# A change to a kernel

A Trainium2 kernel in raw Bass. Each change is traced through the code before it is run; then its result is given, and at the end why.

## The inputs

From the reference program:

~~~python
kernel_name = 'mk_xattn_ffn_d1_seqx_r8_70bb96'
~~~

The reference program's inputs, by name, type and shape:

~~~text
x: float32 [64, 128, 128]
ctx_768: float32 [64, 77, 96]
L0_xattn_wq: float32 [128, 128]
L0_xattn_bq: float32 [128]
L0_xattn_wk: float32 [96, 128]
L0_xattn_bk: float32 [128]
L0_xattn_wv: float32 [96, 128]
L0_xattn_bv: float32 [128]
L0_xattn_wo: float32 [128, 128]
L0_xattn_bo: float32 [128]
L0_ffn_gate_w: float32 [64, 128]
L0_ffn_gate_bias: float32 [64]
L0_ffn_Wg: float32 [64, 88, 128]
L0_ffn_Wu: float32 [64, 88, 128]
L0_ffn_Wd: float32 [64, 128, 88]
L0_ffn_Sg: float32 [176, 128]
L0_ffn_Su: float32 [176, 128]
L0_ffn_Sd: float32 [128, 176]
~~~

## The kernel

This version passes the check below. Parts that the changes do not touch are left out, as marked.

~~~python
from contextlib import ExitStack
import concourse.bass as bass
from concourse import mybir
F32 = mybir.dt.float32
BF16 = mybir.dt.bfloat16
I32 = mybir.dt.int32
ALU = mybir.AluOpType
ACT = mybir.ActivationFunctionType
X = mybir.AxisListType.X
P = 128
NT = 64
D = 128
DC = 96
SK = 77
NH, DH = 16, 8
QH = 4
G = 4
NG = NT // G
E, I = 64, 88
EG = 8
TOPG = 4
K = 8
ROUTED_SCALE = 2.5
EPS = 1e-5
GUESS = float(0x5F3759DF)
HALVES = 2
HG = NG // HALVES
HT = NT * P // HALVES
CAP = HT + P
BT = HT * K // P + E
DUMMY = BT - HT * K // P
XROWS = E * CAP + DUMMY * P
RW = D + K + 1
TOKENS = NT * P
BG = BT // G
STEPS = HALVES * BG // NG
RING = 5
TC = BT // E
WG1 = I + 1
WGU = 2 * I + 1
FAR = 1.0e6
TAKEN = -3.0e38
def moe_block(nc, x, ctxt, wq, bq, wk, bk, wv, bv, wo, bo, gatet, gbias, wgt, wut, wdt, sgt, sut, sdt, out):
    ctx = ExitStack()
    with ctx:
        def sb(name, shape, dt=F32):
            return ctx.enter_context(nc.sbuf_tensor(name, shape, dt))
        def sem(name):
            return ctx.enter_context(nc.semaphore(name))
        routed_rows = [nc.dram_tensor(f"routed_rows{h}", [XROWS, RW], F32, kind="Internal").ap()
                       for h in range(HALVES)]
        normed_t = nc.dram_tensor("normed_t", [NG * P, G * P], F32, kind="Internal").ap()
        expert_out = nc.dram_tensor("expert_out", [TOKENS * K, D], F32, kind="Internal").ap()
# ... lines 54 to 57 left out
        wo_sb = sb("wo_sb", [P, D])
        bo_sb = sb("bo_sb", [1, D])
# ... lines 60 to 66 left out
        ident = sb("ident", [P, P])
        upper = sb("upper", [P, P], BF16)
        ones_bf = sb("ones_bf", [P, P], BF16)
        ones_row = sb("ones_row", [1, P])
        head_bd = sb("head_bd", [P, NH])
        head_mask = sb("head_mask", [P, QH])
        before = sb("before", [P, EG, EG])
# ... lines 74 to 78 left out
        pad_rows = sb("pad_rows", [P, RW])
# ... lines 80 to 86 left out
        pad_row = sb("pad_row", [1, HALVES * E], I32)
        SCW = NH * SK
# ... lines 89 to 97 left out
        shifted = carve(SCW)
        probs = carve(SCW)
        probs_t = carve(NH * P)
# ... lines 101 to 122 left out
        row_max = sb("row_max", [P, 2, 2, QH])
        rden = sb("rden", [P, NH])
        ao = sb("ao", [P, D])
        ao_t = sb("ao_t", [P, P])
# ... lines 127 to 160 left out
        banks = ctx.enter_context(nc.psum_tensor("banks", [P, 8, 512], F32))
        T = [banks[:, 4, :], banks[:, 5, :]]
        M0 = banks[:, 6, :]
        M1 = banks[:, 7, :]
        PX, PH, PY = banks[:, 4, :], banks[:, 5, :], banks[:, 2, :]
        PG = banks[:, 0:2, 0:2 * WGU].rearrange("p b (u w) -> p b u w", w=WGU)
        SHG, SHU, SHO = banks[:, 3, :], banks[:, 6, :], banks[:, 7, :]
        sh_x = sb("sh_x", [P, G * P])
# ... lines 169 to 176 left out
        s_scat = [sem(f"s_scat{i}") for i in range(2)]
        s_pad = sem("s_pad")
        s_norm = [sem(f"s_norm{i}") for i in range(2)]
# ... lines 180 to 193 left out
        p_pt = sem("p_pt")
        p_pv = sem("p_pv")
        p_aot = sem("p_aot")
        p_proj = sem("p_proj")
# ... lines 198 to 209 left out
        a_v = sem("a_v")
        a_exp = sem("a_exp")
        a_pt = sem("a_pt")
        a_aot = sem("a_aot")
        a_xn2t = sem("a_xn2t")
        a_es = sem("a_es")
# ... lines 216 to 223 left out
        d_res = sem("d_res")
        d_xn2 = sem("d_xn2")
        d_chosen = sem("d_chosen")
        d_slots = sem("d_slots")
        d_tab = sem("d_tab")
        d_tabe = sem("d_tabe")
# ... lines 230 to 234 left out
        def wait(eng, s, value):
            if not (isinstance(value, int) and value <= 0):
                eng.wait_ge(s, value)
        def read_four(eng, words, at, top):
            return nc.values_load_multi_w_load_instructions(
                words[0:1, bass.ds(at, G)], engines=[eng], min_val=0, max_val=top,
                skip_runtime_bounds_check_because="the table is worked out within these bounds")[1]
        def scores_view(h):
            return banks[:, 2 * h:2 * h + 2, 0:QH * SK].rearrange("p b (j k) -> p b j k", k=SK)
        def half_view(t, h):
            return t[:, h * SCW // 2:(h + 1) * SCW // 2].rearrange("p (b j k) -> p b j k", b=2, k=SK)
        block = ctx.enter_context(nc.Block())
        @block.sync
        def _(sp):
# ... lines 249 to 253 left out
            def load_ctx(i2, p):
                g = 2 * i2 + p
                wait(sp, p_v, g - 1)
                sp.dma_start(ctx_sb[p][0:DC, :], ctxt[:, bass.ds(g * (G * SK), G * SK)]).then_inc(s_ctx[p], 16)
# ... lines 258 to 264 left out
            for h in range(HALVES):
                sp.dma_start(routed_rows[h][E * CAP:XROWS, :].rearrange("(r p) w -> p r w", p=P),
                             pad_rows[:, :].rearrange("p (a w) -> p a w", a=1).to_broadcast([P, DUMMY, RW])
                             ).then_inc(s_pad, 16)
            def pads(h):
                sp.wait_ge(d_tabe, 2 * h + 2)
                with sp.Fori(0, E // G) as i:
                    ends = read_four(mybir.EngineType.SP, pad_row, i * G + h * E, E * CAP - P)
                    for u in range(G):
                        sp.dma_start(routed_rows[h][bass.ds(ends[u], P), :], pad_rows[:, :]).then_inc(s_pad, 16)
            with sp.Fori(1, HG // 2 + 1) as i2:
                load_ctx(i2, 0)
                load_ctx(i2, 1)
            pads(0)
            with sp.Fori(HG // 2 + 1, NG // 2) as i2:
                load_ctx(i2, 0)
                load_ctx(i2, 1)
            def load_shared(i):
                wait(sp, p_shgu, 2 * i)
                sp.dma_start(sh_x[:, :], normed_t[bass.ds(i * P, P), :]).then_inc(s_shx, 16)
            def load_rows(h, i, q):
                j = STEPS * i + q
                r = q % RING
                if not (isinstance(i, int) and j < RING):
                    sp.wait_ge(d_by, j - (RING - 1))
                    sp.wait_ge(p_bx, j - (RING - 1))
                first_rows = read_four(mybir.EngineType.SP, tile_row, j * G, XROWS - P)
                for u in range(G):
                    sp.dma_start(rin[r][:, u, :], routed_rows[h][bass.ds(first_rows[u], P), :]
                                 ).then_inc(s_rin[r], 16)
            sp.wait_ge(d_slots, HG + 2)
            sp.wait_ge(s_pad, 16 * (HALVES + E))
            sp.wait_ge(d_res, NT)
            for p in range(2):
                sp.wait_ge(s_norm[p], 16 * NG // 2)
            load_shared(0)
            for q in range(STEPS):
                load_rows(0, 0, q)
            with sp.Fori(1, NG // 2) as i:
                load_shared(i)
                for q in range(STEPS):
                    load_rows(0, i, q)
            pads(1)
            for p in range(2):
                sp.wait_ge(s_scat[p], 16 * G * K * NG // 2)
            sp.wait_ge(s_pad, 16 * (HALVES + 2 * E))
            with sp.Fori(NG // 2, NG) as i:
                load_shared(i)
# ... lines 313 to 328 left out
        def _(pool):
# ... lines 330 to 351 left out
            def scatter(h, i2, p):
                pool.wait_ge(d_slots, 2 * i2 + (p + 1))
                pool.sem_inc(g_turn, 1)
                for u in range(G):
                    for k in range(K):
                        nc.gpsimd.indirect_dma_start(
                            out=routed_rows[h], out_offset=bass.IndirectOffsetOnAxis(ap=slots[p][:, u, k:k + 1], axis=0),
                            in_=rows[p][:, u, :], in_offset=None).then_inc(s_scat[p], 16)
            for h in range(HALVES):
                with pool.Fori(h * HG // 2, (h + 1) * HG // 2) as i2:
                    scatter(h, i2, 0)
                    scatter(h, i2, 1)
# ... lines 364 to 374 left out
        def _(act):
# ... lines 376 to 379 left out
            act.dma_start(wo_sb[:, :], wo).then_inc(s_w, 16)
            act.dma_start(bo_sb[:, :], bo.rearrange("(a n) -> a n", a=1)).then_inc(s_w, 16)
            act.dma_start(gate_sb[:, :], gatet).then_inc(s_w, 16)
            act.dma_start(gbias_sb[:, :], gbias.rearrange("(a n) -> a n", a=1).to_broadcast([P, E])).then_inc(s_w, 16)
            act.dma_start(sg_w[:, :], sgt).then_inc(s_wexp, 16)
            act.dma_start(su_w[:, :], sut).then_inc(s_wexp, 16)
            act.dma_start(sd_w[:, :, :], sdt.rearrange("(a i) d -> i a d", i=I)).then_inc(s_wexp, 16)
            def prep_q(gp, p):
                act.wait_ge(p_tr1, gp + 1)
                nc.scalar.activation(xn_t[:, :], M0, ACT.Copy).then_inc(a_xnt, 1)
                act.wait_ge(p_q, gp + 1)
                nc.scalar.activation(q_t[p], M0, ACT.Identity, bias=bq_sb[:, 0:1]).then_inc(a_q, 1)
            def prep_v(gp, p):
                act.wait_ge(p_v, gp + 1)
                if isinstance(gp, int) and gp < 2:
                    act.wait_ge(s_vinit, 1)
                dst = v_aug[p][:, :].rearrange("k (n c) -> k n c", c=DH + 1)[:, :, 0:DH]
                nc.scalar.activation(dst, M0[0:SK, :].rearrange("k (n c) -> k n c", c=DH), ACT.Copy).then_inc(a_v, 1)
            def rest(t):
                for i in range(4):
                    act.wait_ge(p_pt, 4 * t + (i + 1))
                    nc.scalar.activation(probs_t[0:SK, i * 512:(i + 1) * 512], T[i % 2][0:SK, :],
                                         ACT.Copy).then_inc(a_pt, 1)
            def exp(t, h):
                act.wait_ge(d_sub, 2 * t + (h + 1))
                nc.scalar.activation(probs[:, h * SCW // 2:(h + 1) * SCW // 2],
                                     shifted[:, h * SCW // 2:(h + 1) * SCW // 2], ACT.Exp,
                                     scale=float(DH) ** -0.5).then_inc(a_exp, 1)
            def attn_t(t):
                act.wait_ge(p_aot, t + 1)
                nc.scalar.activation(ao_t[:, :], M1[:, 0:P], ACT.Copy).then_inc(a_aot, 1)
            def route(g, i2, p):
                act.wait_ge(p_tr2, g + 1)
                wait(act, s_norm[p], 16 * i2)
                nc.scalar.activation(xn2_t[p][:, :], M0, ACT.Copy).then_inc(a_xn2t, 1)
                act.wait_ge(p_logit, g + 1)
                nc.scalar.activation(es[:, :, :], M0[:, 0:G * E].rearrange("p (u e) -> p u e", e=E), ACT.Exp,
                                     scale=-1.0).then_inc(a_es, 1)
                act.wait_ge(a_xn2t, g + 1)
                act.dma_start(normed_t[bass.ds(g * P, P), :], xn2_t[p][:, :]).then_inc(s_norm[p], 16)
            def step(i2, p, first=False, last=False):
                g = 2 * i2 + p
                for u in range(G):
                    t = G * g + u
                    if not (first and u == 0):
                        rest(t - 1)
                    exp(t, 0)
                    if not (first and u == 0):
                        attn_t(t - 1)
                    exp(t, 1)
                    if u == 0 and not last:
                        prep_q(g + 1, 1 - p)
                    if u == 1 and not last:
                        prep_v(g + 1, 1 - p)
                    if u == 1 and not first:
                        route(g - 1, i2 - 1 + p, 1 - p)
            prep_q(0, 0)
            prep_v(0, 0)
            step(0, 0, first=True)
            step(0, 1)
            with act.Fori(1, NG // 2 - 1) as i2:
                step(i2, 0)
                step(i2, 1)
            step(NG // 2 - 1, 0)
            step(NG // 2 - 1, 1, last=True)
            rest(NT - 1)
            attn_t(NT - 1)
            route(NG - 1, NG // 2 - 1, 1)
            def front(j, p):
                act.wait_ge(p_bx, j + 1)
                nc.scalar.activation(b_xt, PX, ACT.Copy).then_inc(a_bx, 1)
                act.wait_ge(p_bgu, j + 1)
                nc.scalar.activation(b_sig[p], PG[:, :, :, 0:WG1], ACT.Sigmoid).then_inc(a_bsig, 1)
            def expert_steps(i, last=False):
                for q in range(STEPS):
                    j = STEPS * i + q
# ... lines 456 to 483 left out
        def _(dve):
            v = nc.vector
            def drain():
                dve.drain()
            def norm(src_group, dst, st, m, r, ready):
                for u in range(G):
                    v.bn_stats(st[:, u, :], xres[:, bass.ds(src_group * (G * D) + u * D, D)])
                drain()
                for u in range(G):
                    v.bn_aggr(m[:, u, :], st[:, u, :])
                drain()
                v.tensor_scalar(var_eps[:, :], m[:, :, 1], EPS, None, ALU.add)
                v.tensor_scalar(var_half[:, :], m[:, :, 1], -0.5, -0.5 * EPS, ALU.mult, ALU.add)
                drain()
                v.tensor_scalar(guess[:, :], var_eps[:, :].bitcast(I32), 1, None, ALU.arith_shift_right)
                drain()
                v.tensor_scalar(r[:, :].bitcast(I32), guess[:, :], -1.0, GUESS, ALU.mult, ALU.add)
                drain()
                for _ in range(3):
                    v.tensor_tensor(square[:, :], r[:, :], r[:, :], ALU.mult)
                    drain()
                    v.tensor_tensor(square[:, :], square[:, :], var_half[:, :], ALU.mult)
                    drain()
                    v.scalar_tensor_tensor(out=r[:, :], in0=square[:, :], scalar=1.5, in1=r[:, :],
                                           op0=ALU.add, op1=ALU.mult)
                    drain()
                for u in range(G):
                    last = v.tensor_scalar(dst(u), xres[:, bass.ds(src_group * (G * D) + u * D, D)],
                                           m[:, u, 0:1], r[:, u:u + 1], ALU.subtract, ALU.mult)
                last.then_inc(ready, 1)
            def prep_norm(gp):
                wait(dve, p_tr1, gp)
                norm(gp, lambda u: xn[:, u * D:(u + 1) * D], stats, mv, rstd, d_xn)
            def prep_keys(gp, p):
                dve.wait_ge(p_k, gp + 1)
                v.tensor_tensor(
                    k_bd[p].rearrange("p (u j k) -> p u j k", u=G, j=QH),
                    M0[:, 0:G * SK].rearrange("p (u a k) -> p u a k", u=G, a=1).to_broadcast([P, G, QH, SK]),
                    head_mask[:, :].rearrange("p (a j b) -> p a j b", a=1, b=1).to_broadcast([P, G, QH, SK]),
                    ALU.mult).then_inc(d_bd, 1)
            def shift(t, h):
                dve.wait_ge(p_sc, 2 * t + (h + 1))
                v.tensor_reduce(row_max[:, h, :, :], scores_view(h), X, ALU.max)
                drain()
                wait(dve, a_exp, 2 * t + (h - 1))
                v.tensor_tensor(half_view(shifted, h), scores_view(h),
                                row_max[:, h, :, :].rearrange("p b (j a) -> p b j a", a=1).to_broadcast([P, 2, QH, SK]),
                                ALU.subtract).then_inc(d_sub, 1)
            def attn_norm(t):
                dve.wait_ge(p_pv, t + 1)
                pv = M1[:, 0:NH * (DH + 1)].rearrange("p (n c) -> p n c", c=DH + 1)
                v.reciprocal(rden[:, :], pv[:, :, DH])
                drain()
                v.tensor_tensor(ao[:, :].rearrange("p (n c) -> p n c", c=DH), pv[:, :, 0:DH],
                                rden[:, :].rearrange("p (n a) -> p n a", a=1).to_broadcast([P, NH, DH]),
                                ALU.mult).then_inc(d_ao, 1)
            def residual(t):
                dve.wait_ge(p_proj, t + 1)
                xt = xres[:, bass.ds(t * D, D)]
                v.tensor_tensor(xt, M1[:, P:2 * P], xt, ALU.add).then_inc(d_res, 1)
            def route_norm(g, i2, p):
                wait(dve, s_scat[p], 16 * G * K * i2)
                norm(g, lambda u: rows[p][:, u, 0:D], stats2, mv2, rstd2, d_xn2)
                v.tensor_copy(rows[p][:, :, D + K], tok8[:, bass.ds(g * G, G)])
            def route_groups(g):
                dve.wait_ge(a_es, g + 1)
                v.tensor_scalar(tmp[:, :, :], es[:, :, :], 1.0, None, ALU.add)
                drain()
# ... lines 552 to 594 left out
            def route_top(g):
                for u in range(G):
                    v.max(top8[:, u, :], masked[:, u, :])
                drain()
                for u in range(G):
                    v.match_replace(out=taken[:, u, :], in_to_replace=top8[:, u, :], in_values=masked[:, u, :],
                                    imm_value=TAKEN)
                drain()
                v.tensor_scalar(chosen[:, :, :], taken[:, :, :], TAKEN / 2, None, ALU.is_lt).then_inc(d_chosen, 1)
                drain()
                v.tensor_tensor(tmp[:, :, :], score[:, :, :], chosen[:, :, :], ALU.mult)
                drain()
                v.tensor_reduce(score_sum[:, bass.ds(g * G, G)], tmp[:, :, :], X, ALU.add)
            def route_slots(g, p):
                dve.wait_ge(p_rank, g + 1)
                rk = M0[:, 0:G * E].rearrange("p (u e) -> p u e", e=E)
                v.tensor_tensor(tmp2[:, :, :], rk,
                                base[:, :].rearrange("p (a e) -> p a e", a=1).to_broadcast([P, G, E]), ALU.add)
                drain()
                v.tensor_tensor(base[:, :], M0[:, G * E:G * E + E], base[:, :], ALU.add)
                v.tensor_tensor(tmp2[:, :, :], tmp2[:, :, :], chosen[:, :, :], ALU.mult)
                drain()
                for u in range(G):
                    v.max(rows[p][:, u, D:D + K], tmp2[:, u, :])
                drain()
                v.tensor_scalar(slots[p][:, :, :], rows[p][:, :, D:D + K], -1.0, None,
                                ALU.add).then_inc(d_slots, 1)
            def table(h):
# ... lines 623 to 659 left out
                v.tensor_scalar(own_key[E:P, span], M0[0:E, 0:BT], part1[E:P, 0:1], None, ALU.add)
                v.tensor_copy(tile_row[0:1, span], M0[0:1, 0:BT]).then_inc(d_tabe, 1)
                dve.wait_ge(p_tab, 2 * h + 2)
                v.tensor_copy(tile_exp[0:1, span], M0[0:1, 0:BT]).then_inc(d_tabe, 1)
            def step(i2, p, first=False, last=False, half=False):
                g = 2 * i2 + p
                for u in range(G):
                    t = G * g + u
                    shift(t, 0)
                    shift(t, 1)
                    if not (first and u == 0):
                        attn_norm(t - 1)
                    if u == 0 and not last:
                        prep_norm(g + 1)
                    if u == 1:
                        if not last:
                            prep_keys(g + 1, 1 - p)
                        if not first:
                            route_norm(g - 1, i2 - 1 + p, 1 - p)
                    if u == 2 and not first:
                        route_groups(g - 1)
                    if u == 3 and not first:
                        route_top(g - 1)
                    if not (first and u == 0):
                        residual(t - 1)
                    if u == 3 and not first:
                        route_slots(g - 1, 1 - p)
                if half:
                    table(0)
            v.memset(ones_bf[:, :], 1.0)
# ... lines 690 to 701 left out
            drain()
            dve.wait_ge(s_x, 16)
            prep_norm(0)
            prep_keys(0, 0)
            dve.wait_ge(s_xrest, 16)
            dve.wait_ge(s_w, 16 * 10)
            v.tensor_copy(wgu[:, :, I], gate_sb[:, :])
            step(0, 0, first=True)
            step(0, 1)
            with dve.Fori(1, HG // 2) as i2:
                step(i2, 0)
                step(i2, 1)
            step(HG // 2, 0, half=True)
            step(HG // 2, 1)
            with dve.Fori(HG // 2 + 1, NG // 2 - 1) as i2:
                step(i2, 0)
                step(i2, 1)
            step(NG // 2 - 1, 0)
            step(NG // 2 - 1, 1, last=True)
            attn_norm(NT - 1)
            residual(NT - 1)
            drain()
            route_norm(NG - 1, NG // 2 - 1, 1)
            route_groups(NG - 1)
            route_top(NG - 1)
            route_slots(NG - 1, 1)
            table(1)
            v.tensor_scalar(out_scale[:, :], score_sum[:, :], 1e-20, None, ALU.add)
            drain()
            v.reciprocal(out_scale[:, :], out_scale[:, :])
# ... lines 732 to 783 left out
            with dve.Fori(0, NG) as i:
                for r in range(G):
# ... lines 786 to 789 left out
                    v.scalar_tensor_tensor(out=xt, in0=ao[:, :], scalar=out_scale[:, bass.ds(i * G + r, 1)], in1=xt,
                                           op0=ALU.mult, op1=ALU.add).then_inc(d_fin, 1)
                    drain()
        @block.tensor
        def _(pe):
            mm = nc.tensor.matmul
            def prep_q(gp, p):
                pe.wait_ge(d_xn, gp + 1)
                for u in range(G):
                    last = nc.tensor.transpose(M0[:, u * P:(u + 1) * P], xn[:, u * D:(u + 1) * D], ident[:, :])
                last.then_inc(p_tr1, 1)
                pe.wait_ge(a_xnt, gp + 1)
                mm(M0, wq_sb[:, :], xn_t[:, :], start=True, stop=True).then_inc(p_q, 1)
                pe.wait_ge(a_q, gp + 1)
            def prep_k(gp, p, i2):
                pe.wait_ge(s_ctx[p], 16 * i2 + 16)
                mm(M0[:, 0:G * SK], wk_sb[:, :], ctx_sb[p][:, :], start=True, stop=True).then_inc(p_k, 1)
            def prep_v(gp, p):
                pe.wait_ge(d_bd, gp + 1)
                for u in range(G):
                    last = mm(M0[0:SK, u * D:(u + 1) * D], ctx_sb[p][:, u * SK:(u + 1) * SK], wv_sb[:, :],
                              start=True, stop=True)
                last.then_inc(p_v, 1)
            def scores(t, u, p):
                for h in range(2):
                    wait(pe, d_sub, 2 * t + (h - 1))
                    for b in range(2 * h, 2 * h + 2):
                        rws = slice(32 * b, 32 * b + 32)
                        last = mm(banks[:, b, 0:QH * SK], q_t[p][rws, u * P:(u + 1) * P],
                                  k_bd[p][rws, u * QH * SK:(u + 1) * QH * SK], start=True, stop=True)
                    last.then_inc(p_sc, 1)
            def rest(t, u, p, first):
                for i in range(4):
                    if i % 2 == 0:
                        pe.wait_ge(a_exp, 2 * t + (i // 2 + 1))
                    wait(pe, a_pt, 4 * t + (i - 1))
                    for j in range(4):
                        n = 4 * i + j
                        last = nc.tensor.transpose(T[i % 2][0:SK, j * P:(j + 1) * P],
                                                   probs[:, n * SK:(n + 1) * SK], ident[:, :])
                    last.then_inc(p_pt, 1)
                pe.wait_ge(a_pt, 4 * t + 4)
                wait(pe, d_res, t)
                w = DH + 1
                for n in range(NH):
                    last = mm(M1[:, n * w:(n + 1) * w], probs_t[0:SK, n * P:(n + 1) * P],
                              v_aug[p][:, (u * NH + n) * w:(u * NH + n + 1) * w], start=True, stop=True)
                last.then_inc(p_pv, 1)
                pe.wait_ge(d_ao, t + 1)
                nc.tensor.transpose(M1[:, 0:P], ao[:, :], ident[:, :]).then_inc(p_aot, 1)
                pe.wait_ge(a_aot, t + 1)
                mm(M1[:, P:2 * P], ao_t[:, :], wo_sb[:, :], start=True, stop=False)
                mm(M1[:, P:2 * P], ones_row[:, :], bo_sb[:, :], start=False, stop=True).then_inc(p_proj, 1)
            def logits(g, p, preps):
                pe.wait_ge(d_xn2, g + 1)
                pe.wait_ge(a_v, preps)
                for u in range(G):
                    last = nc.tensor.transpose(M0[:, u * P:(u + 1) * P], rows[p][:, u, 0:D], ident[:, :])
                last.then_inc(p_tr2, 1)
                pe.wait_ge(a_xn2t, g + 1)
                for u in range(G):
                    last = mm(M0[:, u * E:(u + 1) * E], xn2_t[p][:, u * P:(u + 1) * P], gate_sb[:, :],
                              start=True, stop=True)
                last.then_inc(p_logit, 1)
            def ranks(g):
                pe.wait_ge(a_es, g + 1)
                pe.wait_ge(d_chosen, g + 1)
                for u in range(G):
                    mm(M0[:, u * E:(u + 1) * E], upper[:, :], chosen[:, u, :], start=True, stop=(u == 0))
                    for b in range(u):
                        mm(M0[:, u * E:(u + 1) * E], ones_bf[:, :], chosen[:, b, :], start=False,
                           stop=(b == u - 1))
                for u in range(G):
                    last = mm(M0[:, G * E:(G + 1) * E], ones_bf[:, :], chosen[:, u, :], start=(u == 0),
                              stop=(u == G - 1))
                last.then_inc(p_rank, 1)
            def table(h):
                pe.wait_ge(d_tab, h + 1)
                for n, t in enumerate((cmp, cmp2)):
                    if n:
                        pe.wait_ge(d_tabe, 2 * h + 1)
                    for c in range(TC):
                        last = mm(M0[0:E, c * E:(c + 1) * E], t[:, c, :], ident[0:E, 0:E], start=True, stop=True)
                    last.then_inc(p_tab, 1)
            def step(i2, p, first=False, last=False, half=False):
                g = 2 * i2 + p
                for u in range(G):
                    t = G * g + u
                    if u == 0:
                        pe.wait_ge(a_q, g + 1)
                        pe.wait_ge(d_bd, g + 1)
                        pe.wait_ge(a_v, g + 1)
                    scores(t, u, p)
                    if not (first and u == 0):
                        rest(t - 1, (u - 1) % G, p if u else 1 - p, first)
                    if u == 0 and not last:
                        prep_q(g + 1, 1 - p)
                        prep_k(g + 1, 1 - p, i2 + p)
                    if u == 1:
                        if not last:
                            prep_v(g + 1, 1 - p)
                        if not first:
                            logits(g - 1, 1 - p, NG if last else g + 2)
                    if u == 3 and not first:
                        ranks(g - 1)
                if half:
                    table(0)
            pe.wait_ge(s_const, 10)
            pe.wait_ge(s_init, 1)
            pe.wait_ge(s_vinit, 1)
            pe.wait_ge(s_w, 16 * 10)
            prep_q(0, 0)
            prep_k(0, 0, 0)
            prep_v(0, 0)
            step(0, 0, first=True)
            step(0, 1)
            with pe.Fori(1, HG // 2) as i2:
                step(i2, 0)
                step(i2, 1)
            step(HG // 2, 0, half=True)
            step(HG // 2, 1)
            with pe.Fori(HG // 2 + 1, NG // 2 - 1) as i2:
                step(i2, 0)
                step(i2, 1)
            step(NG // 2 - 1, 0)
            step(NG // 2 - 1, 1, last=True)
            rest(NT - 1, G - 1, 1, False)
            logits(NG - 1, 1, NG)
            ranks(NG - 1)
            table(1)
            def turn(j, r, round_):
                pe.wait_ge(s_rin[r], 16 * G * round_)
                for u in range(G):
                    last = nc.tensor.transpose(PX[:, u * P:(u + 1) * P], rin[r][:, u, 0:D], ident[:, :])
                last.then_inc(p_bx, 1)
# ... lines 925 to 976 left out
_NAMES = ["x", "ctx_768", "wq", "bq", "wk", "bk", "wv", "bv", "wo", "bo", "gate_w", "gate_bias",
          "Wg", "Wu", "Wd", "Sg", "Su", "Sd"]
def kernel(**inputs):
# ... lines 980 to 996 left out
    for name in _NAMES:
        arr = _np.ascontiguousarray(a[name])
        arrays[f"in_{name}"] = arr
        args.append(nc.dram_tensor(f"in_{name}", arr.shape, _mybir.dt.from_np(arr.dtype), kind="ExternalInput").ap())
    args.append(nc.dram_tensor("out_0", (NT, P, D), _mybir.dt.float32, kind="ExternalOutput").ap())
# ... lines 1002 to 1005 left out
~~~

## The check

Each version is built for the chip and then run in the instruction-level simulator with its race detector on. The run must end, and the outputs must be finite and agree with the reference within bounds. A version can fail by a data race, a semaphore race, a deadlock, NaN or inf, wrong values, a read of memory that it has not written, or a refusal by the build. The simulator fills memory that was never written with NaN and refuses most reads of bytes that still belong to an earlier tile. The race detector takes semaphore waits and drains, with what follows from them, as order. Queue order serves between TensorE's matmuls and transposes, except in the row-tile case below; on another engine it does not order a compute instruction's write after an earlier compute instruction's read, whatever the distance. It also counts as data races, when nothing orders them, two engines on one PSUM bank and 32-partition quadrant, reads included; two matmuls from different row tiles of one tiling mode into one bank and quadrant; and two Pool instructions in which different Q7 cores both read or both write the same 16 partitions, the cores being counted from each operand's start partition. A wait on an engine's compute instruction covers its earlier compute instructions. Most reads of SBUF or PSUM bytes last written under another tensor's name are refused, padding included.

## Change 1, to the kernel above

~~~diff
--- before.py
+++ after.py
@@ -162,6 +162,9 @@
         T = [banks[:, 4, :], banks[:, 5, :]]
         M0 = banks[:, 6, :]
         M1 = banks[:, 7, :]
+        PV = M1[:, 0:NH * (DH + 1)]
+        AOT = M1[:, 0:P]
+        PROJ = M1[:, P:2 * P]
         PX, PH, PY = banks[:, 4, :], banks[:, 5, :], banks[:, 2, :]
         PG = banks[:, 0:2, 0:2 * WGU].rearrange("p b (u w) -> p b u w", w=WGU)
         SHG, SHU, SHO = banks[:, 3, :], banks[:, 6, :], banks[:, 7, :]
@@ -239,10 +242,10 @@
             return nc.values_load_multi_w_load_instructions(
                 words[0:1, bass.ds(at, G)], engines=[eng], min_val=0, max_val=top,
                 skip_runtime_bounds_check_because="the table is worked out within these bounds")[1]
-        def scores_view(h):
+        def bank_scores(h):
             return banks[:, 2 * h:2 * h + 2, 0:QH * SK].rearrange("p b (j k) -> p b j k", k=SK)
-        def half_view(t, h):
-            return t[:, h * SCW // 2:(h + 1) * SCW // 2].rearrange("p (b j k) -> p b j k", b=2, k=SK)
+        def half(t, h):
+            return t[:, h * SCW // 2:(h + 1) * SCW // 2]
         block = ctx.enter_context(nc.Block())
         @block.sync
         def _(sp):
@@ -266,16 +269,16 @@
                 sp.dma_start(routed_rows[h][E * CAP:XROWS, :].rearrange("(r p) w -> p r w", p=P),
                              pad_rows[:, :].rearrange("p (a w) -> p a w", a=1).to_broadcast([P, DUMMY, RW])
                              ).then_inc(s_pad, 16)
-            def pads(h):
-                sp.wait_ge(d_tabe, 2 * h + 2)
-                with sp.Fori(0, E // G) as i:
-                    ends = read_four(mybir.EngineType.SP, pad_row, i * G + h * E, E * CAP - P)
-                    for u in range(G):
-                        sp.dma_start(routed_rows[h][bass.ds(ends[u], P), :], pad_rows[:, :]).then_inc(s_pad, 16)
+            def pads(h, i):
+                ends = read_four(mybir.EngineType.SP, pad_row, i * G + h * E, E * CAP - P)
+                for u in range(G):
+                    sp.dma_start(routed_rows[h][bass.ds(ends[u], P), :], pad_rows[:, :]).then_inc(s_pad, 16)
             with sp.Fori(1, HG // 2 + 1) as i2:
                 load_ctx(i2, 0)
                 load_ctx(i2, 1)
-            pads(0)
+            sp.wait_ge(d_tabe, 2)
+            with sp.Fori(0, E // G) as i:
+                pads(0, i)
             with sp.Fori(HG // 2 + 1, NG // 2) as i2:
                 load_ctx(i2, 0)
                 load_ctx(i2, 1)
@@ -296,17 +299,21 @@
             sp.wait_ge(s_pad, 16 * (HALVES + E))
             sp.wait_ge(d_res, NT)
             for p in range(2):
-                sp.wait_ge(s_norm[p], 16 * NG // 2)
+                sp.wait_ge(s_norm[p], 16 * NG // 2 + 1)
             load_shared(0)
             for q in range(STEPS):
                 load_rows(0, 0, q)
+            sp.wait_ge(d_tabe, 4)
+            pads(1, 0)
+            pads(1, 1)
             with sp.Fori(1, NG // 2) as i:
                 load_shared(i)
                 for q in range(STEPS):
                     load_rows(0, i, q)
-            pads(1)
+                    if q in (2, 7):
+                        pads(1, 2 * i + q // 5)
             for p in range(2):
-                sp.wait_ge(s_scat[p], 16 * G * K * NG // 2)
+                sp.wait_ge(s_scat[p], 16 * G * K * NG // 2 + 1)
             sp.wait_ge(s_pad, 16 * (HALVES + 2 * E))
             with sp.Fori(NG // 2, NG) as i:
                 load_shared(i)
@@ -357,6 +364,9 @@
                         nc.gpsimd.indirect_dma_start(
                             out=routed_rows[h], out_offset=bass.IndirectOffsetOnAxis(ap=slots[p][:, u, k:k + 1], axis=0),
                             in_=rows[p][:, u, :], in_offset=None).then_inc(s_scat[p], 16)
+            for p in range(2):
+                pool.sem_inc(s_scat[p], 1)
+                pool.sem_inc(s_norm[p], 1)
             for h in range(HALVES):
                 with pool.Fori(h * HG // 2, (h + 1) * HG // 2) as i2:
                     scatter(h, i2, 0)
@@ -384,57 +394,71 @@
             act.dma_start(sg_w[:, :], sgt).then_inc(s_wexp, 16)
             act.dma_start(su_w[:, :], sut).then_inc(s_wexp, 16)
             act.dma_start(sd_w[:, :, :], sdt.rearrange("(a i) d -> i a d", i=I)).then_inc(s_wexp, 16)
-            def prep_q(gp, p):
+            def normed_out(gp):
                 act.wait_ge(p_tr1, gp + 1)
                 nc.scalar.activation(xn_t[:, :], M0, ACT.Copy).then_inc(a_xnt, 1)
+            def query_out(gp, p):
                 act.wait_ge(p_q, gp + 1)
                 nc.scalar.activation(q_t[p], M0, ACT.Identity, bias=bq_sb[:, 0:1]).then_inc(a_q, 1)
-            def prep_v(gp, p):
+            def value_out(gp, p):
                 act.wait_ge(p_v, gp + 1)
                 if isinstance(gp, int) and gp < 2:
                     act.wait_ge(s_vinit, 1)
                 dst = v_aug[p][:, :].rearrange("k (n c) -> k n c", c=DH + 1)[:, :, 0:DH]
                 nc.scalar.activation(dst, M0[0:SK, :].rearrange("k (n c) -> k n c", c=DH), ACT.Copy).then_inc(a_v, 1)
-            def rest(t):
-                for i in range(4):
-                    act.wait_ge(p_pt, 4 * t + (i + 1))
-                    nc.scalar.activation(probs_t[0:SK, i * 512:(i + 1) * 512], T[i % 2][0:SK, :],
-                                         ACT.Copy).then_inc(a_pt, 1)
+            def probs_out(t, i):
+                act.wait_ge(p_pt, 4 * t + (i + 1))
+                nc.scalar.activation(probs_t[0:SK, i * 512:(i + 1) * 512], T[i % 2][0:SK, :],
+                                     ACT.Copy).then_inc(a_pt, 1)
             def exp(t, h):
                 act.wait_ge(d_sub, 2 * t + (h + 1))
-                nc.scalar.activation(probs[:, h * SCW // 2:(h + 1) * SCW // 2],
-                                     shifted[:, h * SCW // 2:(h + 1) * SCW // 2], ACT.Exp,
+                nc.scalar.activation(half(probs, h), half(shifted, h), ACT.Exp,
                                      scale=float(DH) ** -0.5).then_inc(a_exp, 1)
             def attn_t(t):
                 act.wait_ge(p_aot, t + 1)
-                nc.scalar.activation(ao_t[:, :], M1[:, 0:P], ACT.Copy).then_inc(a_aot, 1)
-            def route(g, i2, p):
+                nc.scalar.activation(ao_t[:, :], AOT, ACT.Copy).then_inc(a_aot, 1)
+            def normed2_out(g, i2, p):
                 act.wait_ge(p_tr2, g + 1)
-                wait(act, s_norm[p], 16 * i2)
+                act.wait_ge(s_norm[p], 16 * i2 + 1)
                 nc.scalar.activation(xn2_t[p][:, :], M0, ACT.Copy).then_inc(a_xn2t, 1)
+            def logits_out(g, p):
                 act.wait_ge(p_logit, g + 1)
                 nc.scalar.activation(es[:, :, :], M0[:, 0:G * E].rearrange("p (u e) -> p u e", e=E), ACT.Exp,
                                      scale=-1.0).then_inc(a_es, 1)
                 act.wait_ge(a_xn2t, g + 1)
                 act.dma_start(normed_t[bass.ds(g * P, P), :], xn2_t[p][:, :]).then_inc(s_norm[p], 16)
+            def slot(t, u, g, i2, p, one_back=True, two_back=True, scores=True, nextp=True, route=True):
+                if u == 2 and nextp:
+                    value_out(g + 1, 1 - p)
+                if two_back:
+                    attn_t(t - 2)
+                if one_back:
+                    probs_out(t - 1, 0)
+                    probs_out(t - 1, 1)
+                if scores:
+                    exp(t, 0)
+                if one_back:
+                    probs_out(t - 1, 2)
+                if u == 1 and nextp:
+                    query_out(g + 1, 1 - p)
+                if one_back:
+                    probs_out(t - 1, 3)
+                if u == 2 and route:
+                    normed2_out(g - 1, i2 - 1 + p, 1 - p)
+                if scores:
+                    exp(t, 1)
+                if u == 0 and nextp:
+                    normed_out(g + 1)
+                if u == 2 and route:
+                    logits_out(g - 1, 1 - p)
             def step(i2, p, first=False, last=False):
                 g = 2 * i2 + p
                 for u in range(G):
-                    t = G * g + u
-                    if not (first and u == 0):
-                        rest(t - 1)
-                    exp(t, 0)
-                    if not (first and u == 0):
-                        attn_t(t - 1)
-                    exp(t, 1)
-                    if u == 0 and not last:
-                        prep_q(g + 1, 1 - p)
-                    if u == 1 and not last:
-                        prep_v(g + 1, 1 - p)
-                    if u == 1 and not first:
-                        route(g - 1, i2 - 1 + p, 1 - p)
-            prep_q(0, 0)
-            prep_v(0, 0)
+                    slot(G * g + u, u, g, i2, p, one_back=not first or u > 0, two_back=not first or u > 1,
+                         nextp=not last, route=not first)
+            normed_out(0)
+            query_out(0, 0)
+            value_out(0, 0)
             step(0, 0, first=True)
             step(0, 1)
             with act.Fori(1, NG // 2 - 1) as i2:
@@ -442,9 +466,10 @@
                 step(i2, 1)
             step(NG // 2 - 1, 0)
             step(NG // 2 - 1, 1, last=True)
-            rest(NT - 1)
-            attn_t(NT - 1)
-            route(NG - 1, NG // 2 - 1, 1)
+            slot(NT, 0, NG, NG // 2, 0, scores=False, nextp=False)
+            slot(NT + 1, 1, NG, NG // 2, 0, one_back=False, scores=False, nextp=False)
+            normed2_out(NG - 1, NG // 2 - 1, 1)
+            logits_out(NG - 1, 1)
             def front(j, p):
                 act.wait_ge(p_bx, j + 1)
                 nc.scalar.activation(b_xt, PX, ACT.Copy).then_inc(a_bx, 1)
@@ -523,15 +548,15 @@
                     ALU.mult).then_inc(d_bd, 1)
             def shift(t, h):
                 dve.wait_ge(p_sc, 2 * t + (h + 1))
-                v.tensor_reduce(row_max[:, h, :, :], scores_view(h), X, ALU.max)
+                v.tensor_reduce(row_max[:, h, :, :], bank_scores(h), X, ALU.max)
                 drain()
                 wait(dve, a_exp, 2 * t + (h - 1))
-                v.tensor_tensor(half_view(shifted, h), scores_view(h),
+                v.tensor_tensor(half(shifted, h).rearrange("p (b j k) -> p b j k", b=2, k=SK), bank_scores(h),
                                 row_max[:, h, :, :].rearrange("p b (j a) -> p b j a", a=1).to_broadcast([P, 2, QH, SK]),
                                 ALU.subtract).then_inc(d_sub, 1)
             def attn_norm(t):
                 dve.wait_ge(p_pv, t + 1)
-                pv = M1[:, 0:NH * (DH + 1)].rearrange("p (n c) -> p n c", c=DH + 1)
+                pv = PV.rearrange("p (n c) -> p n c", c=DH + 1)
                 v.reciprocal(rden[:, :], pv[:, :, DH])
                 drain()
                 v.tensor_tensor(ao[:, :].rearrange("p (n c) -> p n c", c=DH), pv[:, :, 0:DH],
@@ -540,9 +565,9 @@
             def residual(t):
                 dve.wait_ge(p_proj, t + 1)
                 xt = xres[:, bass.ds(t * D, D)]
-                v.tensor_tensor(xt, M1[:, P:2 * P], xt, ALU.add).then_inc(d_res, 1)
+                v.tensor_tensor(xt, PROJ, xt, ALU.add).then_inc(d_res, 1)
             def route_norm(g, i2, p):
-                wait(dve, s_scat[p], 16 * G * K * i2)
+                dve.wait_ge(s_scat[p], 16 * G * K * i2 + 1)
                 norm(g, lambda u: rows[p][:, u, 0:D], stats2, mv2, rstd2, d_xn2)
                 v.tensor_copy(rows[p][:, :, D + K], tok8[:, bass.ds(g * G, G)])
             def route_groups(g):
@@ -602,6 +627,7 @@
                 drain()
                 v.tensor_scalar(chosen[:, :, :], taken[:, :, :], TAKEN / 2, None, ALU.is_lt).then_inc(d_chosen, 1)
                 drain()
+            def route_sum(g):
                 v.tensor_tensor(tmp[:, :, :], score[:, :, :], chosen[:, :, :], ALU.mult)
                 drain()
                 v.tensor_reduce(score_sum[:, bass.ds(g * G, G)], tmp[:, :, :], X, ALU.add)
@@ -661,29 +687,30 @@
                 v.tensor_copy(tile_row[0:1, span], M0[0:1, 0:BT]).then_inc(d_tabe, 1)
                 dve.wait_ge(p_tab, 2 * h + 2)
                 v.tensor_copy(tile_exp[0:1, span], M0[0:1, 0:BT]).then_inc(d_tabe, 1)
-            def step(i2, p, first=False, last=False, half=False):
+            def step(i2, p, groups_behind=2, last=False, half=False, more_norm=True):
                 g = 2 * i2 + p
                 for u in range(G):
                     t = G * g + u
+                    two_back = groups_behind > 0 or u > 1
+                    if two_back:
+                        attn_norm(t - 2)
                     shift(t, 0)
                     shift(t, 1)
-                    if not (first and u == 0):
-                        attn_norm(t - 1)
-                    if u == 0 and not last:
-                        prep_norm(g + 1)
-                    if u == 1:
-                        if not last:
-                            prep_keys(g + 1, 1 - p)
-                        if not first:
-                            route_norm(g - 1, i2 - 1 + p, 1 - p)
-                    if u == 2 and not first:
+                    if u == 1 and not last:
+                        prep_keys(g + 1, 1 - p)
+                    if two_back:
+                        residual(t - 2)
+                    if u == 0 and groups_behind > 1:
+                        route_slots(g - 2, p)
+                        route_sum(g - 2)
+                    if u == 1 and groups_behind > 0:
+                        drain()
+                        route_norm(g - 1, i2 - 1 + p, 1 - p)
+                    if u == 2 and more_norm:
+                        prep_norm(g + 2)
+                    if u == 3 and groups_behind > 0:
                         route_groups(g - 1)
-                    if u == 3 and not first:
                         route_top(g - 1)
-                    if not (first and u == 0):
-                        residual(t - 1)
-                    if u == 3 and not first:
-                        route_slots(g - 1, 1 - p)
                 if half:
                     table(0)
             v.memset(ones_bf[:, :], 1.0)
@@ -704,20 +731,25 @@
             prep_norm(0)
             prep_keys(0, 0)
             dve.wait_ge(s_xrest, 16)
+            prep_norm(1)
             dve.wait_ge(s_w, 16 * 10)
             v.tensor_copy(wgu[:, :, I], gate_sb[:, :])
-            step(0, 0, first=True)
-            step(0, 1)
+            step(0, 0, groups_behind=0)
+            step(0, 1, groups_behind=1)
             with dve.Fori(1, HG // 2) as i2:
                 step(i2, 0)
                 step(i2, 1)
-            step(HG // 2, 0, half=True)
-            step(HG // 2, 1)
+            step(HG // 2, 0)
+            step(HG // 2, 1, half=True)
             with dve.Fori(HG // 2 + 1, NG // 2 - 1) as i2:
                 step(i2, 0)
                 step(i2, 1)
-            step(NG // 2 - 1, 0)
-            step(NG // 2 - 1, 1, last=True)
+            step(NG // 2 - 1, 0, more_norm=False)
+            step(NG // 2 - 1, 1, last=True, more_norm=False)
+            attn_norm(NT - 2)
+            residual(NT - 2)
+            route_slots(NG - 2, 0)
+            route_sum(NG - 2)
             attn_norm(NT - 1)
             residual(NT - 1)
             drain()
@@ -725,6 +757,7 @@
             route_groups(NG - 1)
             route_top(NG - 1)
             route_slots(NG - 1, 1)
+            route_sum(NG - 1)
             table(1)
             v.tensor_scalar(out_scale[:, :], score_sum[:, :], 1e-20, None, ALU.add)
             drain()
@@ -793,15 +826,20 @@
         @block.tensor
         def _(pe):
             mm = nc.tensor.matmul
-            def prep_q(gp, p):
+            def prep_tokens(gp):
                 pe.wait_ge(d_xn, gp + 1)
+                if not isinstance(gp, int) or gp > 2:
+                    pe.wait_ge(d_slots, gp - 2)
+                elif gp:
+                    pe.wait_ge(a_v, gp)
                 for u in range(G):
                     last = nc.tensor.transpose(M0[:, u * P:(u + 1) * P], xn[:, u * D:(u + 1) * D], ident[:, :])
                 last.then_inc(p_tr1, 1)
+            def prep_q(gp):
                 pe.wait_ge(a_xnt, gp + 1)
                 mm(M0, wq_sb[:, :], xn_t[:, :], start=True, stop=True).then_inc(p_q, 1)
+            def prep_k(gp, p, i2):
                 pe.wait_ge(a_q, gp + 1)
-            def prep_k(gp, p, i2):
                 pe.wait_ge(s_ctx[p], 16 * i2 + 16)
                 mm(M0[:, 0:G * SK], wk_sb[:, :], ctx_sb[p][:, :], start=True, stop=True).then_inc(p_k, 1)
             def prep_v(gp, p):
@@ -818,34 +856,39 @@
                         last = mm(banks[:, b, 0:QH * SK], q_t[p][rws, u * P:(u + 1) * P],
                                   k_bd[p][rws, u * QH * SK:(u + 1) * QH * SK], start=True, stop=True)
                     last.then_inc(p_sc, 1)
-            def rest(t, u, p, first):
-                for i in range(4):
-                    if i % 2 == 0:
-                        pe.wait_ge(a_exp, 2 * t + (i // 2 + 1))
-                    wait(pe, a_pt, 4 * t + (i - 1))
-                    for j in range(4):
-                        n = 4 * i + j
-                        last = nc.tensor.transpose(T[i % 2][0:SK, j * P:(j + 1) * P],
-                                                   probs[:, n * SK:(n + 1) * SK], ident[:, :])
-                    last.then_inc(p_pt, 1)
-                pe.wait_ge(a_pt, 4 * t + 4)
-                wait(pe, d_res, t)
+            def probs_across(t, i):
+                if i % 2 == 0:
+                    pe.wait_ge(a_exp, 2 * t + (i // 2 + 1))
+                wait(pe, a_pt, 4 * t + (i - 1))
+                for j in range(4):
+                    n = 4 * i + j
+                    last = nc.tensor.transpose(T[i % 2][0:SK, j * P:(j + 1) * P],
+                                               probs[:, n * SK:(n + 1) * SK], ident[:, :])
+                last.then_inc(p_pt, 1)
+            def weighted_values(t, u, p, i):
+                if i == 0:
+                    wait(pe, d_res, t)
+                pe.wait_ge(a_pt, 4 * t + (i + 1))
                 w = DH + 1
-                for n in range(NH):
-                    last = mm(M1[:, n * w:(n + 1) * w], probs_t[0:SK, n * P:(n + 1) * P],
+                for n in range(4 * i, 4 * i + 4):
+                    last = mm(PV[:, n * w:(n + 1) * w], probs_t[0:SK, n * P:(n + 1) * P],
                               v_aug[p][:, (u * NH + n) * w:(u * NH + n + 1) * w], start=True, stop=True)
-                last.then_inc(p_pv, 1)
+                if i == 3:
+                    last.then_inc(p_pv, 1)
+            def attn_across(t):
                 pe.wait_ge(d_ao, t + 1)
-                nc.tensor.transpose(M1[:, 0:P], ao[:, :], ident[:, :]).then_inc(p_aot, 1)
+                nc.tensor.transpose(AOT, ao[:, :], ident[:, :]).then_inc(p_aot, 1)
+            def project(t):
                 pe.wait_ge(a_aot, t + 1)
-                mm(M1[:, P:2 * P], ao_t[:, :], wo_sb[:, :], start=True, stop=False)
-                mm(M1[:, P:2 * P], ones_row[:, :], bo_sb[:, :], start=False, stop=True).then_inc(p_proj, 1)
-            def logits(g, p, preps):
+                mm(PROJ, ao_t[:, :], wo_sb[:, :], start=True, stop=False)
+                mm(PROJ, ones_row[:, :], bo_sb[:, :], start=False, stop=True).then_inc(p_proj, 1)
+            def normed2_across(g, p, preps):
                 pe.wait_ge(d_xn2, g + 1)
                 pe.wait_ge(a_v, preps)
                 for u in range(G):
                     last = nc.tensor.transpose(M0[:, u * P:(u + 1) * P], rows[p][:, u, 0:D], ident[:, :])
                 last.then_inc(p_tr2, 1)
+            def logits(g, p):
                 pe.wait_ge(a_xn2t, g + 1)
                 for u in range(G):
                     last = mm(M0[:, u * E:(u + 1) * E], xn2_t[p][:, u * P:(u + 1) * P], gate_sb[:, :],
@@ -871,50 +914,79 @@
                     for c in range(TC):
                         last = mm(M0[0:E, c * E:(c + 1) * E], t[:, c, :], ident[0:E, 0:E], start=True, stop=True)
                     last.then_inc(p_tab, 1)
-            def step(i2, p, first=False, last=False, half=False):
+            def slot(t, u, i2, p, groups_behind=2, new=True, nextp=True, one_back=True):
                 g = 2 * i2 + p
-                for u in range(G):
-                    t = G * g + u
+                two_back = groups_behind > 0 or u > 1
+                before_u, before_p = (u - 1) % G, p if u else 1 - p
+                if u == 2 and nextp:
+                    prep_v(g + 1, 1 - p)
+                if new:
                     if u == 0:
                         pe.wait_ge(a_q, g + 1)
                         pe.wait_ge(d_bd, g + 1)
                         pe.wait_ge(a_v, g + 1)
                     scores(t, u, p)
-                    if not (first and u == 0):
-                        rest(t - 1, (u - 1) % G, p if u else 1 - p, first)
-                    if u == 0 and not last:
-                        prep_q(g + 1, 1 - p)
-                        prep_k(g + 1, 1 - p, i2 + p)
-                    if u == 1:
-                        if not last:
-                            prep_v(g + 1, 1 - p)
-                        if not first:
-                            logits(g - 1, 1 - p, NG if last else g + 2)
-                    if u == 3 and not first:
-                        ranks(g - 1)
+                if two_back:
+                    attn_across(t - 2)
+                if one_back:
+                    probs_across(t - 1, 0)
+                    probs_across(t - 1, 1)
+                if two_back:
+                    project(t - 2)
+                if u == 0 and groups_behind > 1:
+                    ranks(g - 2)
+                if one_back:
+                    probs_across(t - 1, 2)
+                if u == 1 and nextp:
+                    prep_q(g + 1)
+                if one_back:
+                    weighted_values(t - 1, before_u, before_p, 0)
+                    weighted_values(t - 1, before_u, before_p, 1)
+                    probs_across(t - 1, 3)
+                if u == 2 and groups_behind > 0 and new:
+                    normed2_across(g - 1, 1 - p, g + 2 if nextp else NG)
+                if one_back:
+                    weighted_values(t - 1, before_u, before_p, 2)
+                if u == 1 and nextp:
+                    prep_k(g + 1, 1 - p, i2 + p)
+                if one_back:
+                    weighted_values(t - 1, before_u, before_p, 3)
+                if u == 0 and nextp:
+                    prep_tokens(g + 1)
+                if u == 2 and groups_behind > 0 and new:
+                    logits(g - 1, 1 - p)
+            def step(i2, p, groups_behind=2, last=False, half=False):
+                for u in range(G):
+                    slot(G * (2 * i2 + p) + u, u, i2, p, groups_behind=groups_behind, nextp=not last,
+                         one_back=groups_behind > 0 or u > 0)
                 if half:
+                    pe.wait_ge(a_es, 2 * i2 + p)
                     table(0)
             pe.wait_ge(s_const, 10)
             pe.wait_ge(s_init, 1)
             pe.wait_ge(s_vinit, 1)
             pe.wait_ge(s_w, 16 * 10)
-            prep_q(0, 0)
+            prep_tokens(0)
+            prep_q(0)
             prep_k(0, 0, 0)
             prep_v(0, 0)
-            step(0, 0, first=True)
-            step(0, 1)
+            step(0, 0, groups_behind=0)
+            step(0, 1, groups_behind=1)
             with pe.Fori(1, HG // 2) as i2:
                 step(i2, 0)
                 step(i2, 1)
-            step(HG // 2, 0, half=True)
-            step(HG // 2, 1)
+            step(HG // 2, 0)
+            step(HG // 2, 1, half=True)
             with pe.Fori(HG // 2 + 1, NG // 2 - 1) as i2:
                 step(i2, 0)
                 step(i2, 1)
             step(NG // 2 - 1, 0)
             step(NG // 2 - 1, 1, last=True)
-            rest(NT - 1, G - 1, 1, False)
-            logits(NG - 1, 1, NG)
+            slot(NT, 0, NG // 2, 0, new=False, nextp=False)
+            slot(NT + 1, 1, NG // 2, 0, new=False, nextp=False, one_back=False)
+            pe.wait_ge(d_slots, NG - 1)
+            normed2_across(NG - 1, 1, NG)
+            logits(NG - 1, 1)
             ranks(NG - 1)
             table(1)
             def turn(j, r, round_):
~~~

### Trace

1. The diff in order.
- Names PV, AOT and PROJ are views of `M1`, bank 7: columns 0:144, 0:128 and 128:256.
- `scores_view` and `half_view` become `bank_scores` and `half`: banks 0-3 and halves of `shifted`/`probs`.
- SP: `pads(h)` is split; `pads(1, ...)` is spread through the row loads. The waits on `s_norm` and `s_scat` gain 1.
- Pool: one `sem_inc` of 1 on each `s_scat[p]` and `s_norm[p]`.
- ACT: a `slot` function; transposed attention now lags two tiles; `M0` copies are moved.
- DVE: `attn_norm(t - 2)`, `residual(t - 2)`, `prep_norm(g + 2)`, later `route_slots`/`route_sum`, and `table(0)` one group later.
- PE: `rest` is split into `probs_across`, `weighted_values`, `attn_across` and `project`, interleaved with the `M0` work.

2. Views. PV is 16*9 = 144 columns wide, AOT 128, PROJ 128, all in one 512-column bank, at the same addresses as the inline slices. `half(t, h)` gives the same bytes as before. Engines are unchanged: TensorE writes PSUM, ScalarE and VectorE read it, which the Trainium skill's PSUM page allows. No new SBUF name appears. Closed.

3. Do the extra increments of 1 let a wait be met two ways? Before `act.wait_ge(s_norm[p], 16 * i2 + 1)`, ACT has issued i2 DMAs on that semaphore, so the largest possible value is 16*i2 + 1. All of those increments are needed. On `s_scat[p]`, the wait for 16*G*K*i2 + 1 likewise asks for everything issued so far, since further scatters need a later `d_slots`. The SP final waits are full totals too. Closed.

4. Pads. `pads(1, 0)`, `pads(1, 1)`, then i = 1..15 with indices 2i and 2i+1 (`q // 5` is 0 at q=2 and 1 at q=7) give indices 0..31 if NG//2 = 8 means i = 1..7. NG = 64/4 = 16, so i runs 1..7 and the indices run 2..15. With 0 and 1 that makes 16 = E//G, provided `STEPS` exceeds 7. BT = 4096*8/128 + 64 = 320, BG = 80, STEPS = 160/16 = 10. The first figure in this step, 1..15 and 0..31, is replaced by 1..7 and 0..15. `s_pad` still totals 16*(2+128). Closed.

5. Start of the pipeline. PE: `prep_tokens(0)` waits `d_xn` 1, `prep_q(0)` waits `a_xnt` 1, `prep_k` waits `a_q` 1, and `prep_v` waits `d_bd` 1. DVE `prep_norm(1)` waits `p_tr1` 1, which follows PE's last reads of `xn` and, through `d_xn`, the last reads of `mv` and `rstd` by norm 0. In slot 0 `prep_tokens(1)` waits `d_xn` 2 and `a_v` 1, so `M0` is free. Closed.

6. First tiles, checked for races on bank 7.
- Slot 1: PE writes PV for tile 0. `wait(pe, d_res, 0)` is skipped as an integer 0.
- Slot 2: DVE `attn_norm(0)` reads PV after `p_pv` 1. PE `attn_across(0)` waits `d_ao` 1. ACT reads AOT after `p_aot` 1. `project(0)` waits `a_aot` 1. DVE `residual(0)` waits `p_proj` 1. PE `weighted_values(1, ...)` waits `d_res` 1.
Every engine change on the bank has a semaphore. Closed.

7. Is `probs` overwritten early? `exp(t, 0)` follows `probs_out(t - 1, 1)`, whose wait `p_pt` 4(t-1)+2 covers both transposes of half 0. `exp(t, 1)` follows `probs_out(t - 1, 3)`, which covers half 1. A `probs_t` quarter rewritten for tile t-1 is behind `p_pt` of that tile, and PE issued it after all matmuls of tile t-2. TensorE completes matmuls in program order by the skill's TensorE page. Closed.

8. Does every wait at u == 1 have a reachable increment? First trip, g = 0, t = 1. PE: scores, `probs_across(0, 0..2)`, `prep_q(1)`, `weighted_values(0, 0, 0, 0)` with no `d_res` wait, then `prep_k(1)`, giving `p_k` = 2. DVE: `shift(1, ...)`, then `prep_keys(1)` waits `p_k` 2. It is met. `two_back` is false, so no residual is due.

9. Slots 2 to 4. Slot 2 gives `d_res` 1, slot 3 gives `d_res` 2 from `residual(1)`, and slot 4 gives `d_res` 3 from `residual(2)`. PE `weighted_values(3, ..., 0)` in slot 4 waits `d_res` 3. DVE reaches `residual(2)` after two shifts only, because u is 0 there. Met. `prep_tokens(2)` waits `d_xn` 3, from `prep_norm(2)` in slot 2, and `a_v` 2. Met.

10. Second trip at u == 1: g = 1, t = 5. The DVE order in `step` is:
`attn_norm(t - 2)`; `shift(t, 0)`; `shift(t, 1)`; `if u == 1 and not last: prep_keys(g + 1, 1 - p)`; `if two_back: residual(t - 2)`.
So DVE runs `attn_norm(3)`, two shifts, then `prep_keys(2, 0)`, whose first line is `dve.wait_ge(p_k, gp + 1)`, that is `p_k` ≥ 3. Only after that comes `residual(3)`, which lifts `d_res` from 3 to 4.

11. The PE order in slot 5: `scores(5)`, `attn_across(3)` (`d_ao` 4, met), `probs_across(4, 0)` and `(4, 1)`, `project(3)`, `probs_across(4, 2)`, `prep_q(2)`, then `weighted_values(4, 0, 1, 0)`. Its line `if i == 0: wait(pe, d_res, t)` has its own t = 4, so it needs `d_res` ≥ 4. `prep_k(2, 0, 1)`, the source of the third `p_k`, stands after `weighted_values(t - 1, ..., 2)` in the same slot.

12. Can either side be relieved? `p_k` is incremented in the printed `prep_k` only; it stands at 2. `d_res` is incremented in `residual` only; it stands at 3 after `residual(2)`. DVE waits for `p_k` 3 while holding back `residual(3)`; PE waits for `d_res` 4 while holding back `prep_k(2)`. Each queue is in order, so neither passes its wait. The cycle does not depend on timing. The removed code had `prep_k` after `rest(t - 1)` with `d_res` ≥ t-1 from `residual(t - 2)` of the previous DVE slot, so it had no such cycle.

13. Remaining places, briefly. `route_norm(0)` on DVE is behind the blocked line, so the routing hunk, `table(0)` and the phase-two waits are never reached. ACT in slot 5 can complete `query_out(2)` and then stops at `probs_out(4, 3)`. Lines inside `table` and `route_groups` are left out, but they lie after the stall.

14. Weighing: no unordered access was found before tile 5, and the wait cycle there holds on every schedule. The forecast is a hang in group 1, with PE on `d_res` 4 and DVE on `p_k` 3.

Verdict before the run: it deadlocks (chance of passing: 3 in 100).

### Result

The version deadlocked.

~~~text
DeadlockException: Deadlock detected!
simulate(): machine quiescent with 16 timeline(s) still parked — deadlock:
  core 0 I-12332: parked on SemWait { wait: SyncWait { sync_type: semaphore, id: 134, ant_name: Some("p_v"), wait_mode: sem_ge_reg, wait_value: None, wait_reg: Some("SP_tmp_71") }, receive_overhead_ns: 0 }
  core 0 I-1528: parked on SemWait { wait: SyncWait { sync_type: semaphore, id: 169, ant_name: Some("d_slots"), wait_mode: sem_ge_reg, wait_value: None, wait_reg: Some("Pool_tmp_1525") }, receive_overhead_ns: 8 }
  core 0 I-2205: parked on SemWait { wait: SyncWait { sync_type: semaphore, id: 136, ant_name: Some("p_pt"), wait_mode: sem_ge_imm, wait_value: Some(20), wait_reg: None }, receive_overhead_ns: 8 }
  core 0 I-3225: parked on SemWait { wait: SyncWait { sync_type: semaphore, id: 133, ant_name: Some("p_k"), wait_mode: sem_ge_imm, wait_value: Some(3), wait_reg: None }, receive_overhead_ns: 7 }
[cut]
~~~

## Trying a fix

Steps 10 to 12 name it: the `p_k` 3 wait is DVE's `prep_keys(2, 0)`; PE's line is cut. `residual(t - 2)` must come first. The same slip recurs on SP: `d_tabe` 2 now follows group 9, whose `prep_k` needs context 10, loaded only after that wait.

~~~diff
--- before.py
+++ after.py
@@ -274,5 +274,5 @@
                 for u in range(G):
                     sp.dma_start(routed_rows[h][bass.ds(ends[u], P), :], pad_rows[:, :]).then_inc(s_pad, 16)
-            with sp.Fori(1, HG // 2 + 1) as i2:
+            with sp.Fori(1, HG // 2 + 2) as i2:
                 load_ctx(i2, 0)
                 load_ctx(i2, 1)
@@ -280,5 +280,5 @@
             with sp.Fori(0, E // G) as i:
                 pads(0, i)
-            with sp.Fori(HG // 2 + 1, NG // 2) as i2:
+            with sp.Fori(HG // 2 + 2, NG // 2) as i2:
                 load_ctx(i2, 0)
                 load_ctx(i2, 1)
@@ -697,8 +697,8 @@
                     shift(t, 0)
                     shift(t, 1)
+                    if two_back:
+                        residual(t - 2)
                     if u == 1 and not last:
                         prep_keys(g + 1, 1 - p)
-                    if two_back:
-                        residual(t - 2)
                     if u == 0 and groups_behind > 1:
                         route_slots(g - 2, p)
~~~

`residual(3)` needs only `project(3)`, which PE issues before its `d_res` 4 wait, so `prep_k(2)` follows. The drain still separates `residual` from `route_norm`. SP loads contexts 10 and 11 before `d_tabe` 2; they wait for `p_v` 9 and 10, both due before `table(0)`, and each context is still loaded once. The main risk is scratch shared in the left-out part of `table(0)`, which now runs with group 8 half routed. Chance of passing: 87 in 100.

The patched version stopped with an error in the simulator.

~~~text
RuntimeError: Attempt to update semaphore #106 s_scat0 in software dma but it must start at 0 and instead its value is 1
~~~

### A second try, on top of the first

The deadlock of the first try is gone and another fault that it hid now shows. The message is about `s_scat0`, semaphore 106: a software DMA is about to update it and finds 1 where it must find 0. Pool runs `pool.sem_inc(s_scat[p], 1)` before the loops, so the first `indirect_dma_start` in `scatter(0, i2, 0)`, with `.then_inc(s_scat[p], 16)`, meets that 1. Change 1 added the line, and `s_scat1` would fail likewise. The Trainium skill's page on DMA asks that a DMA semaphore be dedicated, start at 0 and be waited on in multiples of 16. By that page's wording, the extra 1 on `s_norm[p]` breaks the same rule. A repair removes both increments and takes the 1 out of all four waits that count it. The helper `wait` covers the literal zero of the first groups.

~~~diff
--- before.py
+++ after.py
@@ -300,5 +300,5 @@
             sp.wait_ge(d_res, NT)
             for p in range(2):
-                sp.wait_ge(s_norm[p], 16 * NG // 2 + 1)
+                sp.wait_ge(s_norm[p], 16 * NG // 2)
             load_shared(0)
             for q in range(STEPS):
@@ -314,5 +314,5 @@
                         pads(1, 2 * i + q // 5)
             for p in range(2):
-                sp.wait_ge(s_scat[p], 16 * G * K * NG // 2 + 1)
+                sp.wait_ge(s_scat[p], 16 * G * K * NG // 2)
             sp.wait_ge(s_pad, 16 * (HALVES + 2 * E))
             with sp.Fori(NG // 2, NG) as i:
@@ -365,7 +365,4 @@
                             out=routed_rows[h], out_offset=bass.IndirectOffsetOnAxis(ap=slots[p][:, u, k:k + 1], axis=0),
                             in_=rows[p][:, u, :], in_offset=None).then_inc(s_scat[p], 16)
-            for p in range(2):
-                pool.sem_inc(s_scat[p], 1)
-                pool.sem_inc(s_norm[p], 1)
             for h in range(HALVES):
                 with pool.Fori(h * HG // 2, (h + 1) * HG // 2) as i2:
@@ -420,5 +417,5 @@
             def normed2_out(g, i2, p):
                 act.wait_ge(p_tr2, g + 1)
-                act.wait_ge(s_norm[p], 16 * i2 + 1)
+                wait(act, s_norm[p], 16 * i2)
                 nc.scalar.activation(xn2_t[p][:, :], M0, ACT.Copy).then_inc(a_xn2t, 1)
             def logits_out(g, p):
@@ -568,5 +565,5 @@
                 v.tensor_tensor(xt, PROJ, xt, ALU.add).then_inc(d_res, 1)
             def route_norm(g, i2, p):
-                dve.wait_ge(s_scat[p], 16 * G * K * i2 + 1)
+                wait(dve, s_scat[p], 16 * G * K * i2)
                 norm(g, lambda u: rows[p][:, u, 0:D], stats2, mv2, rstd2, d_xn2)
                 v.tensor_copy(rows[p][:, :, D + K], tok8[:, bass.ds(g * G, G)])
~~~

Both semaphore pairs again start at 0 and receive only multiples of 16. Each wait still asks for all DMAs issued on its semaphore by then, so no buffer is reused sooner, and the four waits match the version that passed. The new schedule of the other queues stays. What remains is whatever the stop hid: the left-out lines of `table(0)` beside group 8 half routed, and the pads spread through the row loads. Chance of passing: 86 in 100.

The patched version passed the check.

The run confirms that the patched version meets the simulator's start rule for `s_scat` and ends with right outputs; it was not run on a chip. The two patches together cure the faults. The last one adds no order and gives up only the extra increments. The first one puts the loads of contexts 10 and 11 ahead of the pads of half 0 on SP, an order that the passing kernel did not have. The deadlock that the second try names was that of change 1, which the first try removed. The literal zero is that of group 0 alone: the wait of group 1 stands in a loop, and its zero is a run-time value that is met at once. The new interleaving stays. The SP context hunk and the `s_norm` half of the last patch were not tested alone, so the runs do not prove either necessary. The risk in `table(0)` was a guess at left-out lines.

## Why change 1 failed

Two rules decide the case. The code gives the first: an engine passes its waits in program order, so what a peer needs before it can raise a count must stand ahead of the wait for that count.

By the same rule SP has to load context 10 before its wait on `table(0)`, which now follows `step(HG // 2, 1)`; context 11 is not needed by then and comes along because the loop loads pairs. There `prep_k(10, 0, 5)` needs `s_ctx[0]` ≥ 96, and the old range gives 80, counting the i2 = 0 load as likely among the left-out lines. Before the change `table(0)` came one group earlier, and the contexts loaded by then were enough.

The second rule is about the start of a semaphore: one that a software DMA updates has to be at 0 at the first software DMA that uses it. Before the change only DMAs raised `s_scat`.

A chip would hang on the first fault too: the Trainium skill's page on debugging hangs names an unsatisfiable set of semaphore waits as a cause.

The trace in hindsight. The forecast was right, and by the real cause. Steps 10 to 12 decided it and hold on recount. Step 13 left the lines past the stall untested, the context loads before `d_tabe` among them; the patched version widens their range. Step 3 closed the extra increments too early: its count of the waits holds, but it asked only whether a wait could be met two ways and not whether `s_scat[p]` may hold 1 when its first DMA comes. The deadlock hid that fault, because Pool reaches its first scatter only after `route_slots(0)` in group 2, and the stall was in group 1.

To carry over. When a software pipeline's work is reordered on two engines, list each engine's waits and increments for one slot in order and look for crossed pairs, at each trip where another branch becomes active. Here the pair crossed in group 1, before the branches for two groups behind were active. When a block such as `table(0)` moves a group later, recount what a third engine must supply before its wait on that block. When an increment is added to a DMA's semaphore, check its starting value as well as the totals of its waits.
